# A change to a kernel

A Trainium2 kernel in raw Bass. Each change is traced through the code before it is run; then its result is given, and at the end why.

## The inputs

From the reference program:

~~~python
kernel_name = 'mk_audio_tower_d1_tok_audfeat512_r4_9bf9b0'
~~~

The reference program's inputs, by name, type and shape:

~~~text
x: float32 [32, 256, 64]
L0_tok_kernel: float32 [9, 64, 128]
L0_tok_bias: float32 [128]
L0_attn_in_proj_w: float32 [128, 644]
L0_attn_conv_w: float32 [384, 1, 4]
L0_attn_conv_b: float32 [384]
L0_attn_dt_bias: float32 [4]
L0_attn_A_log: float32 [4]
L0_attn_D_skip: float32 [4]
L0_attn_norm_w: float32 [256]
L0_attn_out_proj_w: float32 [256, 128]
L0_ffn_ln_in_g: float32 [128]
L0_ffn_ln_in_b: float32 [128]
L0_ffn_router_w: float32 [128, 16]
L0_ffn_router_b: float32 [16]
L0_ffn_ew1: float32 [16, 128, 512]
L0_ffn_eb1: float32 [16, 512]
L0_ffn_ew2: float32 [16, 512, 128]
L0_ffn_eb2: float32 [16, 128]
L0_ffn_sw1: float32 [128, 256]
L0_ffn_sb1: float32 [256]
L0_ffn_sw2: float32 [256, 128]
L0_ffn_sb2: float32 [128]
L0_ffn_ff_ln_g: float32 [128]
L0_ffn_ff_ln_b: float32 [128]
L0_ffn_ff_w1: float32 [128, 512]
L0_ffn_ff_b1: float32 [512]
L0_ffn_ff_w2: float32 [512, 128]
L0_ffn_ff_b2: float32 [128]
~~~

## The kernel

This version passes the check below. Parts that the changes do not touch are left out, as marked.

~~~python
import concourse.bass as bass
from concourse import mybir
from collections import namedtuple
from contextlib import ExitStack
Unit = namedtuple("Unit", "u n q")
def skewed(eng, body, units, turns=2):
    def unit(i, c):
        return Unit(turns * i + c, i + c // turns, c % turns)
    body(unit(0, 0), None, None)
    body(unit(0, 1), unit(0, 0), None)
    for c in range(turns):
        body(unit(0, c + 2), unit(0, c + 1), unit(0, c))
    rounds = (units - 2) // turns
    with eng.Fori(1, rounds) as i:
        for c in range(turns):
            body(unit(i, c + 2), unit(i, c + 1), unit(i, c))
    for c in range(rounds * turns, units - 2):
        body(unit(0, c + 2), unit(0, c + 1), unit(0, c))
    body(None, unit(0, units - 1), unit(0, units - 2))
    body(None, None, unit(0, units - 1))
def streamed(eng, step, units, turns=2):
    def unit(i, c):
        return Unit(turns * i + c, i + c // turns, c % turns)
    for c in range(turns):
        step(unit(0, c))
    with eng.Fori(1, units // turns) as i:
        for c in range(turns):
            step(unit(i, c))
    for c in range(units // turns * turns, units):
        step(unit(0, c))
# ... lines 31 to 48 left out
def later(eng, counter, value):
    if not isinstance(value, int) or value > 0:
        eng.wait_ge(counter, value)
def audio_tower(nc, x2, tok_kernel, tok_bias, in_proj, conv_w, conv_b, dt_bias, A_log, D_skip, norm_w,
# ... lines 53 to 56 left out
    i32 = mybir.dt.int32
    ALU = mybir.AluOpType
    ACT = mybir.ActivationFunctionType
    AX = mybir.AxisListType
    ds = bass.ds
    SEQS, LIN, CIN, TAPS = 32, 256, 64, 9
    L = LIN - TAPS + 1
    F = 128
    CH = L // 2
    UNITS = SEQS // 2
    NCH = 2 * SEQS
    UT = 2 * L
    NH, HD, NS = 4, 64, 64
    DI = NH * HD
    KC = 4
    PADL = KC - 1
    E, DH, DSH = 16, 512, 256
    NF = DH // 128
    TEMP = 0.7
    EPS = 1e-5
    TOK_EPS = 1e-7
# ... lines 78 to 92 stand in the diff
    ctx = ExitStack()
    with ctx:
        def sb(name, shape, dt=fp32):
            return ctx.enter_context(nc.sbuf_tensor(name, shape, dt))
        def sem(name):
            return ctx.enter_context(nc.semaphore(name))
# ... lines 99 to 129 left out
        tri = sb("tri", [CH, CH], bf16)
        ones_sq = sb("ones_sq", [CH, 128], bf16)
        rev_iota = sb("rev_iota", [128, E])
        region = sb("region", [128, E])
# ... lines 134 to 137 left out
        m1 = sb("m1", [CH, NCH])
        m2 = sb("m2", [CH, NCH])
        VAL = sb("VAL", [CH, 2, NCH])
        TABLE = sb("TABLE", [1, 4 * 128], i32)
        TAIL = sb("TAIL", [1, E], i32)
# ... lines 143 to 148 left out
        zero_src = sb("zero_src", [128, F + 1])
        idx = [sb(f"idx{q}", [128, 16], i32) for q in range(2)]
        seen = sb("seen", [CH, E])
        seen16 = sb("seen16", [CH, E], bf16)
        Hb = sb("Hb", [CH, NCH * F])
        MOE = sb("MOE", [CH, UNITS * 512])
        LG = sb("LG", [CH, NCH * E])
# ... lines 156 to 159 left out
        def take(parts, *shape):
            n = 1
            for k in shape:
                n *= k
            v = arena[0:parts, pos[0]:pos[0] + n]
            pos[0] += n
            assert pos[0] <= ARENA, pos[0]
            if len(shape) == 2:
                v = v.rearrange("p (a b) -> p a b", b=shape[1])
            if len(shape) == 3:
                v = v.rearrange("p (a b c) -> p a b c", b=shape[1], c=shape[2])
            return v
# ... lines 172 to 248 left out
        x_st = [take(128, 4, 2, F + 1) for _ in range(NXS)]
        choosing_at = pos[0]
        key = take(CH, 8, E)
        oh = take(CH, 8, 2, E)
        lg2 = take(CH, 8, E)
        slot = take(CH, 8, E)
        pick = take(CH, 16, E)
        k1 = take(CH, 8)
        slot_f = take(CH, 16)
        newly = take(CH, E)
        mask = take(CH, 4 * E).bitcast(bf16)
# ... lines 260 to 273 left out
        pos[0] = 0
        w1 = take(128, E * EW)
# ... lines 276 to 287 stand in the diff
        fh = take(CH, 4, F)
        fhT = take(128, UT)
        FH = take(128, NF, UT)
        rest = [take(CH, 4 * F) for _ in range(2)]
        h_st = take(CH, 4 * F)
        outb = [take(CH, 4 * F) for _ in range(2)]
        rest2 = take(CH, 4 * F)
        psum = ctx.enter_context(nc.psum_tensor("psum", [128, 8, 512], fp32))
# ... lines 296 to 301 left out
        ld_x = [sem(f"ld_x{n}") for n in range(XPARTS)]
        ld_tok = sem("ld_tok")
        ld_ssm = sem("ld_ssm")
        ld_ffn = sem("ld_ffn")
        zeros_ready = sem("zeros_ready")
        pool_step = sem("pool_step")
        dve_step = sem("dve_step")
        pool_turns = sem("pool_turns")
        bands_ready = sem("bands_ready")
        squares_ready = sem("squares_ready")
        row_squares_ready = sem("row_squares_ready")
        windows_ready = sem("windows_ready")
        wsq_ready = sem("wsq_ready")
        wnorm_ready = sem("wnorm_ready")
        folded = sem("folded")
        hi_ready = sem("hi_ready")
        a_ready = sem("a_ready")
# ... lines 319 to 321 left out
        with nc.Block() as block:
            @block.sync
            def _(sp):
# ... lines 325 to 329 left out
                sp.dma_start(tokw[0:64, 0:5, :], kw[:, 0:TAPS:2, :]).then_inc(ld_tok, 16)
                sp.dma_start(tokw[64:128, 0:4, :], kw[:, 1:TAPS:2, :]).then_inc(ld_tok, 16)
                sp.dma_start(tokb[:, :], rows(tok_bias, CH)).then_inc(ld_tok, 16)
                for dst, src in ((w_in, in_proj), (cw, rows(conv_w, 128)), (cb[:, :], conv_b),
# ... lines 334 to 337 left out
                    with nc.allow_non_contiguous_dma(reason="small vectors"):
                        sp.dma_start(dst, src).then_inc(ld_ssm, 16)
# ... lines 340 to 352 stand in the diff
                nc.gpsimd.memset(diag2, 0.0)
                nc.gpsimd.memset(tri[:, :], 0.0)
                link(pool, pool_step, nc.gpsimd.iota(iota_i, pattern=[[-1, E]], base=E, channel_multiplier=0))
                nc.gpsimd.tensor_copy(rev_iota[:, :], iota_i)
                link(pool, pool_step, nc.gpsimd.iota(iota_r, pattern=[[CAP, E]], base=0, channel_multiplier=0))
                nc.gpsimd.tensor_copy(region[:, :], iota_r)
# ... lines 359 to 391 left out
            def _(act):
# ... lines 393 to 403 left out
            def _(pe):
# ... lines 405 to 415 left out
            def _(dve):
# ... lines 417 to 452 left out
        names = ("x_in0 x_in1 xT_psum hn_hi_ready xT_ready conv_done tanh_done biased h_ready "
# ... lines 454 to 457 left out
                 "spare_filled st_zeroed ve8_ready rs8_ready xst_ready aff_ready hhT_psum hhT_ready lg_psum "
                 "lg_ready up_psum up_used ffn_scaled down_psum moe_ready staged mask_ready ranks_psum "
                 "slots_ready idx_ready seen_ready total_psum tail_ready entry_ready entry_psum "
                 "diff_ready gate_ready wload tails_filled")
        s = {n: sem("a_" + n) for n in names.split()}
        S = namedtuple("S", s)(**s)
# ... lines 464 to 473 stand in the diff
            x2t = x2.rearrange("(n p) c -> p n c", p=128)
            @block.sync
            def _(sp):
                def load(u):
                    later(sp, S.xT_psum, u - 1)
                    sp.dma_start(xin[u % 2], x2t[:, 4 * u:4 * u + 4, :]).then_inc(x_in[u % 2], 16)
                load(0)
                load(1)
                for dst, src in ((lng[:, :], ln_g), (lnb[:, :], ln_b), (rw[:, :], router_w),
# ... lines 483 to 488 left out
                    with nc.allow_non_contiguous_dma(reason="small vectors"):
                        sp.dma_start(dst, src).then_inc(ld_ffn, 16)
                sp.wait_ge(zeros_ready, 1)
# ... lines 492 to 494 left out
                for u in range(2, UNITS):
                    load(u)
                sp.wait_ge(S.po_used, UNITS)
                w1v = w1.rearrange("p (e h) -> p e h", e=E)
                sp.dma_start(w1v[:, :, 0:DH], ew1.rearrange("e d h -> d e h")).then_inc(S.wload, 16)
                sp.dma_start(w1v[:, :, DH + NF:EW], rows(eb2.rearrange("e f -> (e f)"), 128)
                             .rearrange("p o (e f) -> p (o e) f", f=F)).then_inc(S.wload, 16)
# ... lines 502 to 507 stand in the diff
            def _(pe):
                def product(o, stationary, moving, start, stop):
# ... lines 510 to 521 stand in the diff
                    last.then_inc(S.xT_psum, 1)
                def conv(a, b):
                    pe.wait_ge(S.xT_ready, a + 1)
                    if b is not None:
                        pe.wait_ge(S.dtu_ready, b + 1)
                    for j in range(4):
                        t0 = LIN * (j // 2) + CH * (j % 2)
                        for k in range(5):
                            p = 128 if k < 4 else 64
                            last = nc.tensor.matmul(psum[0:CH, 1, j * F:(j + 1) * F],
# ... lines 532 to 541 stand in the diff
                    last.then_inc(S.hnT_psum, 1)
                def dt_projection(b, t):
# ... lines 544 to 550 stand in the diff
                                       [v[:, j // 2, t0:t0 + CH] for v in hnT2[b % 2]],
                                       [v[:, 516:644] for v in w_in2], True, True)
# ... lines 553 to 578 left out
                def x_rows(b):
                    pe.wait_ge(S.ip_used, 5 * b + 3)
                    later(pe, S.scan_done, 2 * b)
                    for j in range(4):
                        for k in range(2):
                            col = j * DI + k * 128
# ... lines 585 to 601 left out
                def decays(c, n):
# ... lines 603 to 608 left out
                    for h in range(NH):
                        for k in range(2):
                            col = (h % 2) * L + k * CH
# ... lines 612 to 630 left out
                def output(c):
# ... lines 632 to 640 left out
                    for j in range(4):
                        last = nc.tensor.matmul(psum[0:CH, 4, 480 + j:481 + j],
# ... lines 643 to 662 stand in the diff
                    last.then_inc(S.lg_psum, 1)
                def shared_up(d, b):
# ... lines 665 to 668 left out
                    for k in range(2):
                        nc.tensor.matmul(psum[:, 2 + k, 0:UT], w_s1[:, k * 128:(k + 1) * 128], hhT,
                                         start=True, stop=True).then_inc(S.up_psum, 1)
                def shared_down(d, a, b):
# ... lines 673 to 676 left out
                        pe.wait_ge(S.tanh_done, a + 1)
                    elif b is not None:
# ... lines 679 to 722 stand in the diff
                for n in range(4):
                    last = nc.tensor.transpose(psum[0:1, 1, n * 128:(n + 1) * 128], entry[:, n:n + 1],
# ... lines 725 to 727 left out
            def _(act):
                def x_copy(a):
                    act.wait_ge(S.xT_psum, a + 1)
                    later(act, S.conv_done, a)
                    nc.scalar.activation(xT, psum[:, 0, :], ACT.Copy).then_inc(S.xT_ready, 1)
                def tanh(a):
                    act.wait_ge(S.conv_done, a + 1)
                    later(act, S.biased, a)
                    for j in range(4):
                        last = nc.scalar.activation(v_t[:, j * F:(j + 1) * F], psum[0:CH, 1, j * F:(j + 1) * F],
                                                    ACT.Tanh, scale=scale[:, 4 * a + j:4 * a + j + 1])
                    last.then_inc(S.tanh_done, 1)
                def relu(a):
                    act.wait_ge(S.biased, a + 1)
                    nc.scalar.activation(Hb[:, rows_of(a)], v_b, ACT.Relu).then_inc(S.h_ready, 1)
# ... lines 743 to 748 left out
                def silu(b, k):
# ... lines 750 to 754 left out
                    if what == "z":
                        nc.scalar.activation(Z[b % 2][:, part, :], i, ACT.Silu).then_inc(S.ip_used, 1)
# ... lines 757 to 769 left out
                def hhT_copy(d):
                    if d == 0:
                        act.wait_ge(ld_ffn, 16 * 15)
                    act.wait_ge(S.hhT_psum, d + 1)
                    nc.scalar.activation(hhT, psum[:, 0, 0:UT], ACT.Identity, scale=lng[:, 0:1],
                                         bias=lnb[:, 0:1]).then_inc(S.hhT_ready, 1)
                def stage(d):
# ... lines 777 to 783 stand in the diff
                def shared_silu(d):
                    later(act, S.down_psum, d)
                    for k in range(2):
                        act.wait_ge(S.up_psum, 2 * d + k + 1)
                        nc.scalar.activation(SH[:, k, :], psum[:, 2 + k, 0:UT], ACT.Silu,
                                             bias=b_s1[:, k:k + 1]).then_inc(S.up_used, 1)
                def residual_input(d):
                    act.wait_ge(S.aff_ready, d + 1)
                    for j in range(4):
                        h = Hb[:, 4 * F * d + j * F:4 * F * d + (j + 1) * F]
                        nc.scalar.activation(h, h, ACT.Identity, scale=r1p[:, 4 * d + j:4 * d + j + 1],
# ... lines 795 to 806 stand in the diff
                    if c is not None: square(c, 1)
# ... lines 808 to 821 stand in the diff
                def add_bias(a):
                    pool.wait_ge(S.tanh_done, a + 1)
                    later(pool, S.h_ready, a)
                    nc.gpsimd.tensor_tensor(v_b.rearrange("p (j f) -> p j f", f=F),
                                            v_t.rearrange("p (j f) -> p j f", f=F),
                                            tokb[:, :].unsqueeze(1).broadcast_to([CH, 4, F]),
# ... lines 828 to 855 left out
                def rs8_of(c):
                    pool.wait_ge(S.ve8_ready, c + 1)
# ... lines 858 to 886 stand in the diff
            def _(dve):
                V = nc.vector
                def own(ins):
                    link(dve, S.dve_link, ins)
                def hn_rest(a):
                    dve.wait_ge(S.hn_hi_ready, a + 1)
                    V.tensor_tensor(hnT2[a % 2][1][:, :, PADL:],
                                    psum[:, 0, 0:UT].rearrange("p (b t) -> p b t", b=2),
                                    hnT2[a % 2][0][:, :, PADL:].bitcast(fp32),
                                    ALU.subtract).then_inc(S.hnT_ready, 1)
# ... lines 897 to 913 left out
                def dt_first(b):
                    dve.wait_ge(S.pd_ready, b + 1)
                    ins = V.tensor_tensor(uu.rearrange("p (j h) -> p j h", h=NH),
                                          psum[0:CH, 1, :].rearrange("p (j n) -> p j n", n=128)
                                          [:, :, 124:128],
                                          dtb[:, :].unsqueeze(1).broadcast_to([CH, 4, NH]), ALU.add)
                    ins.then_inc(S.dtu_ready, 1)
                    dve.wait_ge(S.dtu_ready, b + 1)
                    later(dve, S.exp_ready, b)
                    V.scalar_tensor_tensor(nab, uu, -1.0, uu, ALU.mult, ALU.min)\
                        .then_inc(S.nab_ready, 1)
# ... lines 925 to 947 left out
                def scans(c, n):
                    w = 2 * c + n
                    dve.wait_ge(S.pb_ready, w + 1)
                    for g in range(2):
                        V.tensor_tensor_scan(
                            L0.rearrange("p h t -> p (h t)")[:, g * 2 * L:(g + 1) * 2 * L],
                            psum[0:CH, 5 + g, 0:2 * L], diag2.rearrange("p h t -> p (h t)"),
                            0.0, ALU.mult, ALU.add)
                    for h in range(NH):
                        col = (h % 2) * L + CH
                        last = V.tensor_tensor_scan(L1[:, h, :], psum[0:CH, 5 + h // 2, col:col + CH],
                                                    ident[0:CH, 0:CH], 0.0, ALU.mult, ALU.add)
                    last.then_inc(S.scan_done, 1)
                def decayed_scores(c, n):
                    w = 2 * c + n
                    dve.wait_ge(S.scan_done, w + 1)
                    dve.wait_ge(S.g_ready, w + 1)
                    later(dve, S.y_psum, w)
                    V.tensor_tensor(M0, L0, psum[0:CH, 4, 0:L].unsqueeze(1).broadcast_to([CH, NH, L]),
                                    ALU.mult)
                    V.tensor_tensor(M1, L1, psum[0:CH, 4, L:L + CH].unsqueeze(1)
                                    .broadcast_to([CH, NH, CH]), ALU.mult).then_inc(S.m_ready, 1)
# ... lines 970 to 979 left out
                def sum_squares(c):
                    dve.wait_ge(S.sq_ready, 2 * c + 2)
                    V.tensor_tensor(Sq[:, 0, :], Sq[:, 0, :], Sq[:, 1, :], ALU.add)\
                        .then_inc(S.sq_summed, 1)
                def mean_squares(c):
                    dve.wait_ge(S.pr_ready, c + 1)
                    V.tensor_scalar(ms, psum[0:CH, 4, 480:484], 1.0 / DI, EPS, ALU.mult, ALU.add)\
                        .then_inc(S.ms_ready, 1)
                def residual(c):
                    dve.wait_ge(S.rr_ready, c + 1)
                    dve.wait_ge(S.po_ready, c + 1)
                    for j in range(4):
                        row = Hb[:, 4 * F * c + j * F:4 * F * c + (j + 1) * F]
                        last = V.scalar_tensor_tensor(row, psum[0:CH, 7, j * F:(j + 1) * F],
                                                      rr[:, j:j + 1], row, ALU.mult, ALU.add)
                    last.then_inc(S.po_used, 1)
                def new_stats(c):
# ... lines 997 to 1010 left out
                def normed(d):
                    dve.wait_ge(S.rs8_ready, d + 1)
                    if d >= NXS:
                        dve.wait_ge(scattered[d % NXS], 128 * (d // NXS))
# ... lines 1015 to 1023 left out
                def logits(d):
                    dve.wait_ge(S.lg_psum, d + 1)
                    V.tensor_tensor(LG[:, 4 * E * d:4 * E * (d + 1)].rearrange("p (j e) -> p j e", e=E),
                                    psum[0:CH, 0, 0:4 * E].rearrange("p (j e) -> p j e", e=E),
                                    rb[:, :].unsqueeze(1).broadcast_to([CH, 4, E]),
                                    ALU.add).then_inc(S.lg_ready, 1)
                def shared_out(d):
                    dve.wait_ge(S.down_psum, d + 1)
                    V.tensor_tensor(MOE[:, rows_of(d)].rearrange("p (j f) -> p j f", f=F),
# ... lines 1033 to 1076 stand in the diff
                for t in range(STEPS):
                    a, b, c, d = at(t, 0), at(t, 1), at(t, 2), at(t, 3)
                    if t == 3:
                        dve.wait_ge(ld_ffn, 16 * 15)
# ... lines 1081 to 1103 stand in the diff
                own(V.tensor_scalar(t0_, cnt, (BLK - 1) / 2.0, 1.0 / BLK, ALU.add, ALU.mult))
                own(V.tensor_scalar(t1_, t0_, 8388608.0, None, ALU.add))
                own(V.tensor_scalar(blocks, t1_, -8388608.0, None, ALU.add))
                V.tensor_scalar(rows_over, blocks, -float(BLK), float(CAP), ALU.mult, ALU.add)
                own(V.tensor_tensor_scan(cumP, blocks, blocks, 0.0, ALU.add, ALU.max))
                own(V.tensor_tensor(le, cumP.unsqueeze(1).broadcast_to([128, 2, E]),
# ... lines 1110 to 1118 left out
                V.tensor_tensor(gsum, m2[:, :], m1[:, :], ALU.subtract).then_inc(S.diff_ready, 1)
# ... lines 1120 to 1127 left out
        def stepper(eng, counter):
            at = [0]
            def begin(done):
                at[0] = done
            def step(ins):
                at[0] = at[0] + 1
                ins.then_inc(counter, 1)
# ... lines 1135 to 1154 stand in the diff
                    if c:
                        at = pe.value_load(TABLE[0:1, ds(c.u + EOFF, 1)], min_val=0, max_val=(E - 1) * EW)
                    if b:
                        pe.wait_ge(X.w1_ready, b.u + 1)
                        pe.wait_ge(X.hT_ready, b.u + 1)
# ... lines 1160 to 1166 stand in the diff
                        pe.wait_ge(x_here[a.q], 16 * (a.n + 1))
                        later(pe, X.hT_ready, a.u - 1)
                        nc.tensor.transpose(psum[:, a.q % 2, 0:BLK], xb[a.q][:, 0:F], ident[:, :])\
                            .then_inc(X.xT_psum, 1)
                    if c:
                        pe.wait_ge(X.eh_ready, c.u + 1)
                        later(pe, X.yo_ready, c.u - 1)
                        for k in range(NF):
                            last = nc.tensor.matmul(psum[:, 4 + c.q % 2, 0:F],
                                                    EHT[c.q % 2][:, k * 128:(k + 1) * 128],
# ... lines 1177 to 1183 stand in the diff
                    act.wait_ge(X.up_psum, t.u + 1)
                    later(act, X.down_psum, t.u - 1)
# ... lines 1186 to 1209 stand in the diff
                    if t:
# ... lines 1211 to 1229 stand in the diff
        y_here = (D.y0, D.y1)
        stored = (D.st0, D.st1)
        with nc.Block() as block:
            outv = out.rearrange("(g p) f -> p g f", p=CH)
            @block.sync
            def _(sp):
                yv = y_tokens.rearrange("(p r) f -> p r f", p=CH)
                def load(u):
# ... lines 1238 to 1241 left out
                def store(u):
                    sp.wait_ge(D.out_ready, u.u + 1)
# ... lines 1244 to 1248 left out
                for q in range(2):
                    sp.wait_ge(stored[q], 32 * (UNITS // 2))
            @block.gpsimd
            def _(pool):
                own_begin, own = stepper(pool, D.own)
                def body(a, b, c):
# ... lines 1255 to 1271 left out
            def _(dve):
# ... lines 1273 to 1303 left out
                def final(c):
                    dve.wait_ge(D.down_psum, c.u + 1)
# ... lines 1306 to 1391 left out
~~~

## The check

Each version is built for the chip and then run in the instruction-level simulator with its race detector on. The run must end, and the outputs must be finite and agree with the reference within bounds. A version can fail by a data race, a semaphore race, a deadlock, NaN or inf, wrong values, a read of memory that it has not written, or a refusal by the build. The simulator fills memory that was never written with NaN and refuses most reads of bytes that still belong to an earlier tile. The race detector takes semaphore waits and drains, with what follows from them, as order. Queue order serves between TensorE's matmuls and transposes, except in the row-tile case below; on another engine it does not order a compute instruction's write after an earlier compute instruction's read, whatever the distance. It also counts as data races, when nothing orders them, two engines on one PSUM bank and 32-partition quadrant, reads included; two matmuls from different row tiles of one tiling mode into one bank and quadrant; and two Pool instructions in which different Q7 cores both read or both write the same 16 partitions, the cores being counted from each operand's start partition. A wait on an engine's compute instruction covers its earlier compute instructions. Most reads of SBUF or PSUM bytes last written under another tensor's name are refused, padding included.

## Change 1, to the kernel above

~~~diff
--- before.py
+++ after.py
@@ -78,15 +78,15 @@
     LAM = 1.0 / (1.0 + TOK_EPS)
     T = SEQS * L
     BLK = 128
-    NBLK = (2 * T) // BLK + E
-    NBLK += NBLK % 2
+    NBLK = (2 * T) // BLK + E - 1
     CAP = (T // BLK + 1) * BLK
     SPARE = E + 1
     SLOTS = E * CAP + SPARE * BLK
-    NO_ROW = float(1 << 20)
+    NO_ROW = 1 << 20
     EXP1 = 2.718281828459045
-    PAIRS = UNITS // 2
-    NXS = 5
+    NXS = 4
+    GROUPS = [range(max(2 * m - 1, 0), min(2 * m + 1, UNITS)) for m in range(UNITS // 2 + 1)]
+    ROUTE_AT = [min(2 * m + 4, UNITS + 3) for m in range(UNITS // 2 + 1)]
     EW = DH + NF + F
     x_slots = nc.dram_tensor("x_slots", (SLOTS, F + 1), fp32, kind="Internal").ap()
     y_tokens = nc.dram_tensor("y_tokens", (CH * 2 * NCH, F), fp32, kind="Internal").ap()
@@ -276,12 +276,11 @@
         w2 = take(128, E * EW)
         assert pos[0] <= routed_at
         pos[0] = routed_at
-        xb = [take(128, F + 1) for _ in range(4)]
-        y_row = [take(128, 1).bitcast(i32) for _ in range(4)]
+        xb = [take(128, F + 1) for _ in range(8)]
         hT = [take(128, F) for _ in range(2)]
         w1_blk = [take(128, EW) for _ in range(4)]
         EHT = [take(128, DH) for _ in range(2)]
-        YO = [take(128, F) for _ in range(4)]
+        YO = [take(128, F) for _ in range(8)]
         pos[0] = 0
         GY = [take(CH, 8, F) for _ in range(2)]
         mo = [take(CH, 4, F) for _ in range(2)]
@@ -340,13 +339,13 @@
             @block.gpsimd
             def _(pool):
                 nc.gpsimd.memset(zero_src[:, 0:F], 0.0)
-                nc.gpsimd.memset(zero_src[:, F:F + 1], NO_ROW).then_inc(zeros_ready, 1)
+                nc.gpsimd.memset(zero_src[:, F:F + 1].bitcast(i32), NO_ROW).then_inc(zeros_ready, 1)
                 nc.gpsimd.memset(minus_half[:, :], -0.5)
                 nc.gpsimd.memset(euler[:, :], EXP1)
                 nc.gpsimd.memset(eps_row[:, :], EPS)
                 nc.gpsimd.memset(ones_col[:, :], 1.0)
                 for q in range(2):
-                    nc.gpsimd.memset(idx[q][:, :], 1 << 20)
+                    nc.gpsimd.memset(idx[q][:, :], NO_ROW)
                 nc.gpsimd.memset(ones_sq[:, :], 1.0)
                 nc.gpsimd.memset(band, 1.0)
                 nc.gpsimd.memset(ident[:, :], 0.0)
@@ -464,10 +463,15 @@
         x_in = (S.x_in0, S.x_in1)
         scattered = [sem(f"scattered{q}") for q in range(NXS)]
         chunks = (("z", 0, 3), ("x", 0, 2), ("x", 1, 2), ("z", 1, 3), ("bc", 2, 3))
-        SCAT = 5
-        STEPS = UNITS + SCAT + 1
+        STEPS = UNITS + 6
         def at(t, lag):
             return t - lag if 0 <= t - lag < UNITS else None
+        def routed(t):
+            return ROUTE_AT.index(t) if t in ROUTE_AT else None
+        def routed_before(t):
+            return len([m for m in ROUTE_AT if m < t])
+        def group_of(u):
+            return (u + 1) // 2
         def rows_of(u):
             return slice(4 * F * u, 4 * F * (u + 1))
         with nc.Block() as block:
@@ -502,6 +506,11 @@
                 for e in range(E):
                     sp.dma_start(w2[:, e * EW:e * EW + DH].rearrange("p (c d) -> p c d", d=F),
                                  ew2[e].rearrange("(c p) d -> p c d", p=128)).then_inc(S.wload, 16)
+                sp.wait_ge(S.tail_ready, 1)
+                for e in range(E):
+                    to = sp.value_load(TAIL[0:1, e:e + 1], min_val=0, max_val=E * CAP - BLK)
+                    sp.dma_start(x_slots[ds(to, BLK), :], zero_src[:, :]).then_inc(S.tails_filled, 16)
+                sp.wait_ge(S.tails_filled, 16 * E)
                 sp.wait_ge(S.spare_filled, 16 * SPARE)
                 sp.wait_ge(S.wload, 16 * (E + 2))
             @block.tensor
@@ -510,12 +519,9 @@
                     nc.tensor.matmul(o, stationary[0], moving[0], start=start, stop=False)
                     nc.tensor.matmul(o, stationary[0], moving[1], start=False, stop=False)
                     return nc.tensor.matmul(o, stationary[1], moving[0], start=False, stop=stop)
-                def x_transposes(a, d):
+                def x_transposes(a):
                     pe.wait_ge(x_in[a % 2], 16 * (a // 2 + 1))
-                    if d is not None:
-                        pe.wait_ge(S.hhT_ready, d + 1)
-                    else:
-                        later(pe, S.hnT_ready, a)
+                    later(pe, S.hnT_ready, a)
                     for j in range(4):
                         last = nc.tensor.transpose(psum[:, 0, j * 128:(j + 1) * 128], xin[a % 2][:, j, :],
                                                    ident[:, :])
@@ -532,10 +538,11 @@
                                                     xT[0:p, t0 + 2 * k:t0 + 2 * k + CH], tokw[0:p, k, :],
                                                     start=(k == 0), stop=(k == 4))
                     last.then_inc(S.conv_done, 1)
-                def hn_transposes(a, d):
+                def hn_transposes(a, d, t):
                     pe.wait_ge(S.hn_ready, a + 1)
                     if d is not None:
                         pe.wait_ge(S.lg_ready, d + 1)
+                    later(pe, S.slots_ready, routed_before(t + 1))
                     for j in range(4):
                         last = nc.tensor.transpose(psum[:, 0, j * CH:(j + 1) * CH], hn[:, j, :],
                                                    ident[0:CH, 0:CH])
@@ -544,7 +551,6 @@
                     pe.wait_ge(S.hnT_ready, b + 1)
                     pe.wait_ge(S.tanh_done, b + 1)
                     later(pe, S.moe_ready, t - 3)
-                    later(pe, S.slots_ready, (t - 3) // 2)
                     for j in range(4):
                         t0 = PADL + CH * (j % 2)
                         last = product(psum[0:CH, 1, 128 * j:128 * j + 128],
@@ -643,20 +649,22 @@
                                                 Sq[:, 0, j * CH:(j + 1) * CH], ones_col[:, :],
                                                 start=True, stop=True)
                     last.then_inc(S.pr_ready, 1)
-                def hh_transposes(d, t):
+                def hh_transposes(d, a, t):
                     pe.wait_ge(S.xst_ready, d + 1)
-                    later(pe, S.hnT_ready, min(t, UNITS))
-                    later(pe, S.lg_ready, d)
+                    if a is not None:
+                        pe.wait_ge(S.xT_ready, a + 1)
+                    else:
+                        pe.wait_ge(S.hnT_ready, UNITS)
+                        pe.wait_ge(S.lg_ready, d)
+                        pe.wait_ge(S.slots_ready, routed_before(t))
                     for j in range(4):
                         last = nc.tensor.transpose(psum[:, 0, j * CH:(j + 1) * CH],
                                                    x_st[d % NXS][0:CH, j, 0, 0:F], ident[0:CH, 0:CH])
                     last.then_inc(S.hhT_psum, 1)
-                def logits(d, a):
+                def logits(d):
                     if d == 0:
                         pe.wait_ge(ld_ffn, 16 * 15)
                     pe.wait_ge(S.hhT_ready, d + 1)
-                    if a is not None:
-                        pe.wait_ge(S.xT_ready, a + 1)
                     for j in range(4):
                         last = nc.tensor.matmul(psum[0:CH, 0, j * E:(j + 1) * E],
                                                 hhT[:, j * CH:(j + 1) * CH], rw[:, :], start=True, stop=True)
@@ -679,44 +687,47 @@
                         pe.wait_ge(S.dtu_ready, b + 1)
                     else:
                         later(pe, S.moe_ready, d)
-                        later(pe, S.slots_ready, d // 2)
                     for j in range(4):
                         for k in range(2):
                             last = nc.tensor.matmul(psum[0:CH, 1, j * F:(j + 1) * F],
                                                     SH[:, k, j * CH:(j + 1) * CH], w_s2[:, k, :],
                                                     start=(k == 0), stop=(k == 1))
                     last.then_inc(S.down_psum, 1)
-                def ranks(n):
-                    pe.wait_ge(S.mask_ready, n + 1)
-                    pe.wait_ge(S.moe_ready, 2 * n + 2)
-                    later(pe, S.seen_ready, n)
-                    nc.tensor.matmul(psum[0:CH, 1, 0:8 * E], tri[:, :], mask, start=True, stop=False)
-                    for g in range(1, 8):
-                        nc.tensor.matmul(psum[0:CH, 1, g * E:8 * E], ones_sq[:, 0:CH],
-                                         mask[:, 0:(8 - g) * E], start=False, stop=False)
-                    nc.tensor.matmul(psum[0:CH, 1, 0:8 * E].rearrange("p (g e) -> p g e", e=E),
-                                     ones_sq[:, 0:CH], seen16[:, :].unsqueeze(1).broadcast_to([CH, 8, E]),
+                def ranks(m):
+                    pe.wait_ge(S.mask_ready, m + 1)
+                    later(pe, S.seen_ready, m)
+                    later(pe, S.lg_ready, GROUPS[m][-1] + 1)
+                    n = 4 * len(GROUPS[m])
+                    o = psum[0:CH, 0, 128:128 + n * E]
+                    nc.tensor.matmul(o, tri[:, :], mask[:, 0:n * E], start=True, stop=False)
+                    for g in range(1, n):
+                        nc.tensor.matmul(o[:, g * E:n * E], ones_sq[:, 0:CH], mask[:, 0:(n - g) * E],
+                                         start=False, stop=False)
+                    nc.tensor.matmul(o.rearrange("p (g e) -> p g e", e=E),
+                                     ones_sq[:, 0:CH], seen16[:, :].unsqueeze(1).broadcast_to([CH, n, E]),
                                      start=False, stop=True).then_inc(S.ranks_psum, 1)
                 for t in range(STEPS):
                     a, b, c, d = at(t, 0), at(t, 1), at(t, 2), at(t, 3)
+                    m = routed(t)
                     if c is not None: scores(c, 0); decays(c, 0)
-                    if d is not None: hh_transposes(d, t)
                     if b is not None: dt_projection(b, t); projection(b, 0, None)
-                    if a is not None: x_transposes(a, d)
+                    if a is not None: x_transposes(a)
                     if b is not None: projection(b, 1, d)
-                    if d is not None: logits(d, a)
                     if a is not None: conv(a, b)
+                    if d is not None: hh_transposes(d, a, t)
                     if c is not None: mix(c, 0); scores(c, 1); decays(c, 1)
+                    if d is not None: logits(d)
+                    if m is not None: ranks(m)
                     if b is not None: projection(b, 2, None); projection(b, 3, None); x_rows(b)
                     if d is not None: shared_up(d, b)
                     if c is not None: mix(c, 1)
                     if b is not None: projection(b, 4, d)
                     if c is not None: output(c)
                     if d is not None: shared_down(d, a, b)
-                    if a is not None: hn_transposes(a, d)
-                    if d is not None and d % 2: ranks(d // 2)
-                pe.wait_ge(S.seen_ready, PAIRS)
+                    if a is not None: hn_transposes(a, d, t)
+                pe.wait_ge(S.seen_ready, len(GROUPS))
                 pe.wait_ge(S.lg_ready, UNITS)
+                pe.wait_ge(S.moe_ready, UNITS)
                 nc.tensor.matmul(psum[:, 0, 0:E], ones_sq[:, :], seen16[:, :], start=True, stop=True)\
                     .then_inc(S.total_psum, 1)
                 pe.wait_ge(S.entry_ready, 1)
@@ -777,7 +788,7 @@
                     act.wait_ge(S.xst_ready, d + 1)
                     if d < NXS:
                         act.wait_ge(S.st_zeroed, d + 1)
-                    nc.scalar.activation(x_st[d % NXS][0:CH, :, :, F].rearrange("p j k -> p (j k)"),
+                    nc.scalar.activation(x_st[d % NXS][0:CH, :, :, F].bitcast(i32).rearrange("p j k -> p (j k)"),
                                          row_ids[:, 8 * d:8 * d + 8], ACT.Copy)
                     nc.scalar.activation(x_st[d % NXS][0:CH, :, 1, 0:F], x_st[d % NXS][0:CH, :, 0, 0:F],
                                          ACT.Copy).then_inc(S.staged, 1)
@@ -795,12 +806,13 @@
                                              bias=nmr[:, 4 * d + j:4 * d + j + 1])
                 for t in range(STEPS):
                     a, b, c, d = at(t, 0), at(t, 1), at(t, 2), at(t, 3)
-                    if d is not None: hhT_copy(d)
                     if b is not None: silu(b, 0)
                     if a is not None: x_copy(a)
                     if b is not None: silu(b, 1)
                     if d is not None: stage(d)
-                    if a is not None: tanh(a); relu(a)
+                    if a is not None: tanh(a)
+                    if d is not None: hhT_copy(d)
+                    if a is not None: relu(a)
                     if c is not None: square(c, 0)
                     if b is not None: silu(b, 2); silu(b, 3)
                     if d is not None: shared_silu(d)
@@ -808,14 +820,9 @@
                     if b is not None: silu(b, 4)
                     if d is not None: residual_input(d)
                     if a is not None: hnT_copy(a)
-                act.wait_ge(S.tail_ready, 1)
-                for e in range(E):
-                    to = act.value_load(TAIL[0:1, e:e + 1], min_val=0, max_val=E * CAP - BLK)
-                    act.dma_start(x_slots[ds(to, BLK), :], zero_src[:, :]).then_inc(S.tails_filled, 16)
                 act.wait_ge(S.diff_ready, 1)
                 nc.scalar.activation(LG[:, :], LG[:, :], ACT.Exp, scale=1.0 / TEMP)
                 nc.scalar.activation(e2, gsum, ACT.Exp, scale=1.0 / TEMP).then_inc(S.gate_ready, 1)
-                act.wait_ge(S.tails_filled, 16 * E)
             @block.gpsimd
             def _(pool):
                 last_slot = pool.to_reg(SLOTS - 1)
@@ -858,29 +865,30 @@
                     nc.gpsimd.tensor_tensor(rs8[:, :], ve8[:, :], minus_half[0:CH, 0:8], ALU.pow)\
                         .then_inc(S.rs8_ready, 1)
                 def scatter(u, js):
+                    g = group_of(u)
                     if js[0] == 0:
-                        pool.wait_ge(S.idx_ready, u // 2 + 1)
+                        pool.wait_ge(S.idx_ready, g + 1)
                         pool.sem_inc(pool_turns)
                         pool.wait_ge(S.staged, u + 1)
                         pool.sem_inc(pool_turns)
                     for j in js:
                         for k in range(2):
-                            col = 8 * (u % 2) + 2 * j + k
+                            col = 8 * (u - GROUPS[g][0]) + 2 * j + k
                             nc.gpsimd.indirect_dma_start(
                                 out=x_slots, out_offset=bass.IndirectOffsetOnAxis(
-                                    ap=idx[u // 2 % 2][:, col:col + 1], axis=0),
+                                    ap=idx[g % 2][:, col:col + 1], axis=0),
                                 in_=x_st[u % NXS][:, j, k, :], in_offset=None,
                                 bounds_check=last_slot, oob_is_err=False).then_inc(scattered[u % NXS], 16)
                 for t in range(STEPS):
-                    a, b, c, u = at(t, 0), at(t, 1), at(t, 2), at(t, SCAT + 1)
+                    a, b, c, u, v = at(t, 0), at(t, 1), at(t, 2), at(t, 5), at(t, 6)
                     if b is not None: exp_of(b)
-                    if u is not None: scatter(u, (0, 1))
+                    if v is not None: scatter(v, (2, 3))
                     if a is not None: add_bias(a)
                     if c is not None: gate(c, 0)
                     if b is not None: decay_of(b)
                     if a is not None: rstd_of(a)
                     if c is not None: gate(c, 1); rr_of(c); rs8_of(c)
-                    if u is not None: scatter(u, (2, 3))
+                    if u is not None: scatter(u, (0, 1))
                 for q in range(NXS):
                     pool.wait_ge(scattered[q], 128 * len(range(q, UNITS, NXS)))
             @block.vector
@@ -1033,44 +1041,48 @@
                                     psum[0:CH, 1, :].rearrange("p (j f) -> p j f", f=F),
                                     b_s2[:, :].unsqueeze(1).broadcast_to([CH, 4, F]), ALU.add)\
                         .then_inc(S.moe_ready, 1)
-                over_e = lambda v: v.unsqueeze(2).broadcast_to([CH, 8, E])
-                each_g = lambda v: v.unsqueeze(1).broadcast_to([CH, 8, E])
-                def choose(n):
-                    g = slice(8 * n, 8 * n + 8)
-                    lg = LG[:, 8 * E * n:8 * E * (n + 1)].rearrange("p (g e) -> p g e", e=E)
-                    rev = each_g(rev_iota[0:CH, :])
-                    dve.wait_ge(S.lg_ready, 2 * n + 2)
+                def choose(m):
+                    n = 4 * len(GROUPS[m])
+                    g = slice(4 * GROUPS[m][0], 4 * GROUPS[m][0] + n)
+                    over_e = lambda v: v.unsqueeze(2).broadcast_to([CH, n, E])
+                    rev = rev_iota[0:CH, :].unsqueeze(1).broadcast_to([CH, n, E])
+                    lg = LG[:, g.start * E:g.stop * E].rearrange("p (g e) -> p g e", e=E)
+                    first, second = oh[:, 0:n, 0, :], oh[:, 0:n, 1, :]
+                    kk, ll, kx = key[:, 0:n, :], lg2[:, 0:n, :], k1[:, 0:n]
+                    dve.wait_ge(S.lg_ready, GROUPS[m][-1] + 1)
                     own(V.tensor_reduce(m1[:, g], lg, AX.X, ALU.max))
-                    own(V.tensor_tensor(key, lg, over_e(m1[:, g]), ALU.is_equal))
-                    own(V.tensor_tensor(key, key, rev, ALU.mult))
-                    own(V.tensor_reduce(k1, key, AX.X, ALU.max))
-                    own(V.tensor_tensor(oh[:, :, 0, :], rev, over_e(k1), ALU.is_equal))
-                    own(V.scalar_tensor_tensor(lg2, oh[:, :, 0, :], -3.0e38, lg, ALU.mult, ALU.add))
-                    own(V.tensor_reduce(m2[:, g], lg2, AX.X, ALU.max))
-                    own(V.tensor_tensor(key, lg2, over_e(m2[:, g]), ALU.is_equal))
-                    own(V.tensor_tensor(key, key, rev, ALU.mult))
-                    own(V.tensor_reduce(k1, key, AX.X, ALU.max))
-                    own(V.tensor_tensor(oh[:, :, 1, :], rev, over_e(k1), ALU.is_equal))
-                    V.tensor_tensor(mask.rearrange("p (g e) -> p g e", e=E), oh[:, :, 0, :],
-                                    oh[:, :, 1, :], ALU.add).then_inc(S.mask_ready, 1)
-                def slots(n):
-                    dve.wait_ge(S.ranks_psum, n + 1)
-                    V.tensor_tensor(slot, psum[0:CH, 1, 0:8 * E].rearrange("p (g e) -> p g e", e=E),
-                                    each_g(region[0:CH, :]), ALU.add).then_inc(S.slots_ready, 1)
-                    own(V.tensor_reduce(newly, oh.rearrange("p g k e -> p e (g k)"), AX.X, ALU.add))
+                    own(V.tensor_tensor(kk, lg, over_e(m1[:, g]), ALU.is_equal))
+                    own(V.tensor_tensor(kk, kk, rev, ALU.mult))
+                    own(V.tensor_reduce(kx, kk, AX.X, ALU.max))
+                    own(V.tensor_tensor(first, rev, over_e(kx), ALU.is_equal))
+                    own(V.scalar_tensor_tensor(ll, first, -3.0e38, lg, ALU.mult, ALU.add))
+                    own(V.tensor_reduce(m2[:, g], ll, AX.X, ALU.max))
+                    own(V.tensor_tensor(kk, ll, over_e(m2[:, g]), ALU.is_equal))
+                    own(V.tensor_tensor(kk, kk, rev, ALU.mult))
+                    own(V.tensor_reduce(kx, kk, AX.X, ALU.max))
+                    own(V.tensor_tensor(second, rev, over_e(kx), ALU.is_equal))
+                    V.tensor_tensor(mask[:, 0:n * E].rearrange("p (g e) -> p g e", e=E), first, second,
+                                    ALU.add).then_inc(S.mask_ready, 1)
+                def slots(m):
+                    n = 4 * len(GROUPS[m])
+                    dve.wait_ge(S.ranks_psum, m + 1)
+                    V.tensor_tensor(slot[:, 0:n, :],
+                                    psum[0:CH, 0, 128:128 + n * E].rearrange("p (g e) -> p g e", e=E),
+                                    region[0:CH, :].unsqueeze(1).broadcast_to([CH, n, E]), ALU.add)\
+                        .then_inc(S.slots_ready, 1)
+                    own(V.tensor_reduce(newly, oh[:, 0:n, :, :].rearrange("p g k e -> p e (g k)"), AX.X,
+                                        ALU.add))
                     V.tensor_tensor(seen16[:, :], seen[:, :], newly, ALU.add).then_inc(S.seen_ready, 1)
                     own(V.tensor_tensor(seen[:, :], seen[:, :], newly, ALU.add))
-                def rows_to(n):
-                    dve.wait_ge(S.slots_ready, n + 1)
+                    dve.wait_ge(S.slots_ready, m + 1)
                     for k in range(2):
-                        last = V.tensor_tensor(pick.rearrange("p (g k) e -> p g k e", k=2)[:, :, k, :],
-                                               oh[:, :, k, :], slot, ALU.mult)
+                        last = V.tensor_tensor(pick[:, 0:2 * n, :].rearrange("p (g k) e -> p g k e", k=2)[:, :, k, :],
+                                               oh[:, 0:n, k, :], slot[:, 0:n, :], ALU.mult)
                     own(last)
-                    own(V.tensor_reduce(slot_f, pick, AX.X, ALU.add))
-                    for u in (2 * n - 4, 2 * n - 3):
-                        if u >= 0:
-                            dve.wait_ge(scattered[u % NXS], 128 * (u // NXS + 1))
-                    V.tensor_copy(idx[n % 2][0:CH, :], slot_f).then_inc(S.idx_ready, 1)
+                    own(V.tensor_reduce(slot_f[:, 0:2 * n], pick[:, 0:2 * n, :], AX.X, ALU.add))
+                    for u in (GROUPS[m - 2] if m > 1 else ()):
+                        dve.wait_ge(scattered[u % NXS], 128 * (u // NXS + 1))
+                    V.tensor_copy(idx[m % 2][0:CH, 0:2 * n], slot_f[:, 0:2 * n]).then_inc(S.idx_ready, 1)
                 for q in range(NXS):
                     V.memset(x_st[q].rearrange("p j k f -> p (j k f)")[96:128, :], 0.0)\
                         .then_inc(S.st_zeroed, 1)
@@ -1081,23 +1093,24 @@
                         V.tensor_scalar(b_s2[:, :], b_s2[:, :], 0.25, None, ALU.mult)
                         V.tensor_scalar(w_s2[:, :, :], w_s2[:, :, :], 0.25, None, ALU.mult)\
                             .then_inc(S.ffn_scaled, 1)
+                    m = routed(t)
+                    if c is not None: scans(c, 0)
+                    if b is not None: dt_first(b)
+                    if c is not None: decayed_scores(c, 0)
                     if d is not None: normed(d)
-                    if b is not None: dt_first(b)
-                    if c is not None: scans(c, 0); decayed_scores(c, 0)
                     if b is not None: dt_rest(b)
-                    if t - 4 in range(1, UNITS, 2): rows_to((t - 4) // 2)
+                    if m is not None: choose(m)
                     if c is not None: skip_add(c, 0); scans(c, 1); decayed_scores(c, 1)
                     if a is not None: stats(a)
                     if d is not None: logits(d)
+                    if m is not None: slots(m)
                     if c is not None: skip_add(c, 1)
                     if a is not None: norm(a)
                     if b is not None: x_scale(b)
-                    if d is not None and d % 2: choose(d // 2)
-                    if c is not None: sum_squares(c); mean_squares(c)
+                    if c is not None: sum_squares(c); mean_squares(c); residual(c)
                     if d is not None: shared_out(d)
                     if a is not None: hn_rest(a)
-                    if c is not None: residual(c); new_stats(c)
-                    if d is not None and d % 2: slots(d // 2)
+                    if c is not None: new_stats(c)
                 dve.wait_ge(S.total_psum, 1)
                 own(V.tensor_copy(cnt, psum[:, 0, 0:E]))
                 V.tensor_tensor(TAIL[:, :], cnt[0:1, :], region[0:1, :], ALU.add).then_inc(S.tail_ready, 1)
@@ -1135,20 +1148,18 @@
                 eng.wait_ge(counter, at[0])
             return begin, step
         XROW, EOFF = 0, 2 * 128
-        names = ("xb0 xb1 xb2 xb3 xT_psum hT_ready w1_ready up_psum eh_ready down_psum yo_ready "
-                 "row_ready yst0 yst1 yst2 yst3")
+        names = "xT_psum hT_ready w1_ready up_psum eh_ready down_psum yo_ready"
         X = namedtuple("X", names)(*[sem("x_" + n) for n in names.split()])
-        x_here = (X.xb0, X.xb1, X.xb2, X.xb3)
-        y_stored = (X.yst0, X.yst1, X.yst2, X.yst3)
+        x_here = [sem(f"x_here{q}") for q in range(8)]
+        y_stored = [sem(f"y_stored{q}") for q in range(8)]
         with nc.Block() as block:
             @block.sync
             def _(sp):
                 def load(t):
                     row = sp.value_load(TABLE[0:1, ds(t.u + XROW, 1)], min_val=0, max_val=SLOTS - BLK)
-                    later(sp, X.xT_psum, t.u - 3)
-                    later(sp, X.row_ready, t.u - 3)
+                    later(sp, y_stored[t.q], 16 * t.n)
                     sp.dma_start(xb[t.q], x_slots[ds(row, BLK), :]).then_inc(x_here[t.q], 16)
-                streamed(sp, load, NBLK, 4)
+                streamed(sp, load, NBLK, 8)
             @block.tensor
             def _(pe):
                 def body(a, b, c):
@@ -1160,7 +1171,7 @@
                         later(pe, X.eh_ready, b.u - 1)
                         for k in range(NF):
                             last = nc.tensor.matmul(psum[:, 2 + b.q % 2, k * 128:(k + 1) * 128],
-                                                    w1_blk[b.q][:, k * 128:(k + 1) * 128], hT[b.q % 2],
+                                                    w1_blk[b.q % 4][:, k * 128:(k + 1) * 128], hT[b.q % 2],
                                                     start=True, stop=True)
                         last.then_inc(X.up_psum, 1)
                     if a:
@@ -1177,7 +1188,7 @@
                                                     w2[:, ds(at + k * F, F)], start=(k == 0),
                                                     stop=(k == NF - 1))
                         last.then_inc(X.down_psum, 1)
-                skewed(pe, body, NBLK, 4)
+                skewed(pe, body, NBLK, 8)
             @block.scalar
             def _(act):
                 def act_up(t):
@@ -1186,24 +1197,22 @@
                     for k in range(NF):
                         last = nc.scalar.activation(EHT[t.q % 2][:, k * 128:(k + 1) * 128],
                                                     psum[:, 2 + t.q % 2, k * 128:(k + 1) * 128],
-                                                    ACT.Silu, bias=w1_blk[t.q][:, DH + k:DH + k + 1])
+                                                    ACT.Silu, bias=w1_blk[t.q % 4][:, DH + k:DH + k + 1])
                     last.then_inc(X.eh_ready, 1)
-                streamed(act, act_up, NBLK, 4)
+                streamed(act, act_up, NBLK, 8)
             @block.gpsimd
             def _(pool):
                 last_row = pool.to_reg(CH * 2 * NCH - 1)
                 def scatter(t):
-                    pool.wait_ge(X.row_ready, t.u + 1)
-                    pool.sem_inc(pool_turns)
                     pool.wait_ge(X.yo_ready, t.u + 1)
                     pool.sem_inc(pool_turns)
                     nc.gpsimd.indirect_dma_start(
-                        out=y_tokens, out_offset=bass.IndirectOffsetOnAxis(ap=y_row[t.q], axis=0),
+                        out=y_tokens, out_offset=bass.IndirectOffsetOnAxis(ap=xb[t.q][:, F:F + 1].bitcast(i32), axis=0),
                         in_=YO[t.q], in_offset=None, bounds_check=last_row, oob_is_err=False)\
                         .then_inc(y_stored[t.q], 16)
-                streamed(pool, scatter, NBLK, 4)
-                for q in range(4):
-                    pool.wait_ge(y_stored[q], 16 * (NBLK // 4))
+                streamed(pool, scatter, NBLK, 8)
+                for q in range(8):
+                    pool.wait_ge(y_stored[q], 16 * len(range(q, NBLK, 8)))
             @block.vector
             def _(dve):
                 def body(t, _, c):
@@ -1211,19 +1220,17 @@
                         at = dve.value_load(TABLE[0:1, ds(t.u + EOFF, 1)], min_val=0, max_val=(E - 1) * EW)
                         later(dve, X.eh_ready, t.u - 3)
                         later(dve, X.yo_ready, t.u - 3)
-                        nc.vector.tensor_copy(w1_blk[t.q], w1[:, ds(at, EW)]).then_inc(X.w1_ready, 1)
+                        nc.vector.tensor_copy(w1_blk[t.q % 4], w1[:, ds(at, EW)]).then_inc(X.w1_ready, 1)
                         dve.wait_ge(X.xT_psum, t.u + 1)
                         later(dve, X.up_psum, t.u - 1)
                         nc.vector.tensor_scalar(hT[t.q % 2], psum[:, t.q % 2, 0:BLK], lng[:, 0:1],
                                                 lnb[:, 0:1], ALU.mult, ALU.add).then_inc(X.hT_ready, 1)
-                        later(dve, y_stored[t.q], 16 * t.n)
-                        nc.vector.tensor_copy(y_row[t.q], xb[t.q][:, F:F + 1]).then_inc(X.row_ready, 1)
                     if c:
                         dve.wait_ge(X.down_psum, c.u + 1)
                         later(dve, y_stored[c.q], 16 * c.n)
                         nc.vector.tensor_tensor(YO[c.q], psum[:, 4 + c.q % 2, 0:F],
-                                                w1_blk[c.q][:, DH + NF:EW], ALU.add).then_inc(X.yo_ready, 1)
-                skewed(dve, body, NBLK, 4)
+                                                w1_blk[c.q % 4][:, DH + NF:EW], ALU.add).then_inc(X.yo_ready, 1)
+                skewed(dve, body, NBLK, 8)
         names = ("y0 y1 h_ready mixed ve_ready rs_ready fh_ready fhT_psum fhT_ready "
                  "up_psum up_used down_psum rest_ready out_ready st0 st1 own dve_own")
         D = namedtuple("D", names)(*[sem("d_" + n) for n in names.split()])
~~~

### Trace

1. The diff in order.
 - Constants: NBLK 140→139, NO_ROW becomes an int, NXS 5→4, GROUPS/ROUTE_AT replace pairs.
 - Arena: xb and YO 4→8, y_row gone.
 - First block: memsets of `zero_src` as i32 and of `idx`.
 - Helpers: STEPS, `routed`, `routed_before`, `group_of`.
 - SP: tail fills moved here from ACT.
 - PE: new waits in x, hn and hh transposes; waits dropped from dt_projection, logits and shared_down; `ranks(m)` moved from bank 1 to bank 0, columns 128 up; new issue order.
 - ACT: row ids written as i32; `hhT_copy` after `tanh`.
 - Pool: scatter by group, halves at lags 5 and 6.
 - DVE: choose/slots by group, `rows_to` merged, new order.
 - Expert block: turns 8, semaphore lists, xb's last column as scatter index, `w1_blk[q % 4]`.

2. NBLK. T=32·248=7936, so 2T/128=124. Is 139 enough blocks? The sum of 16 ceilings is at most (15872+16·127)/128=139.9, so 139. At least 124 are real, leaving at most 15 spare against SPARE=17. It covers the worst case.

3. `skewed` with 139 units and 8 turns: rounds=137//8=17. The prologue issues units 0..9, Fori i=1..16 reaches unit 8·16+9=137, the remainder c=136 issues 138, and the tail drains 137 and 138. `streamed`: 17 rounds give 0..135, then 136..138. Final Pool waits are 16·18 for q=0..2 and 16·17 for the rest. Counts match.

4. Row ids as i32. NO_ROW=1048576 exceeds both bounds: SLOTS−1=131199 and 15871. A copy into an i32 view converts row values below 2^24 exactly. The (j k) merge has a uniform step of 129. In experts, xb's last column holds those bits, and the transpose reads only 0:F. Tail rows carry NO_ROW and are dropped. The values hold.

5. Expert buffer reuse. Load u+8 waits `y_stored[t.q]` ≥ 16·n. Scatter u waits `yo_ready`, which follows down, eh, up, hT and the transpose of u. Thus both readers of xb[q] have ended. YO[q] waits on the same semaphore. `w1_blk` of u−4 is free by `eh_ready` ≥ u−3 and `yo_ready` ≥ u−3; 8i+c keeps u%4 equal to q%4. PSUM banks alternate with the u−1 waits intact. Can two loads be in flight on one `x_here[q]`? The second needs the first's scatter finished, so no.

6. Space. xb+YO add 516+512 floats and y_row drops 4, a net 1024. One x_st less frees 1032. ARENA and `routed_at` are on omitted lines, so no total can be formed. Semaphores rise by 7 in X and fall by one in `scattered`; the total is not printed.

7. Group schedule. GROUPS: [0], [1,2], ... [13,14], [15]. ROUTE_AT: 4,6,...,18,19. STEPS=22: the u lag 5 ends at t=20, v lag 6 at t=21. `group_of(15)`=8, column 0. Unit 1: group 1, columns 0..7; unit 2: columns 8..15. Units match columns.

8. x_st reuse. `normed(d)` at t=d+3 waits `scattered[d%4]` ≥ 128·(d//4), hence both halves of unit d−4. The (2,3) half issues on Pool at t=(d−4)+6=d+2, the preceding step. For d=4 that is t=6, before DVE's t=7. `idx[m%2]` waits on GROUPS[m−2]; at m=8 unit 12 went at t=18, before t=19. No cycle.

9. Deadlock around the new order. At t=4 PE's `hh_transposes(1)` needs `xst_ready` 2. DVE first runs scans(c,0), dt_first and decayed_scores(c,0), whose PE inputs were issued earlier in the step. conv needs `dtu_ready`, issued before normed. `hn_transposes` needs `slots_ready` 1, and slots(0) precedes norm(a) on DVE. ranks needs the mask from choose, placed before. No cycle appears in the printed lines.

10. Bank 0 within one step, t=4: a=4, d=1, m=0. PE: x_transposes(4), ACT x_copy; hh_transposes(1) after `xT_ready` 5; ACT hhT_copy; logits(1) after `hhT_ready` 2 writes `psum[0:CH, 0, 0:64]` and raises `lg_psum` to 2. Directly after comes ranks(0), with `o = psum[0:CH, 0, 128:128 + n * E]`, columns 128..191 of the same bank.

11. Is DVE's evacuation of logits(1) over before ranks(0) writes? DVE `logits(d)` waits `S.lg_psum, d + 1`, reads `psum[0:CH, 0, 0:4 * E]` and raises `lg_ready` to 2. The waits in ranks(0) are:
 - `mask_ready` ≥ 1. choose(0) raises it, and on DVE choose(m) is issued before logits(d), so it covers nothing of logits(1).
 - `later(pe, S.seen_ready, 0)`, which emits nothing.
 - `later(pe, S.lg_ready, GROUPS[m][-1] + 1)`, which is 1. Unit 0's read met that at t=3.
 No wait asks for `lg_ready` ≥ 2. DVE's read of bank 0, quadrants 0..3, is therefore unordered with the PE writes into the same bank and quadrants. Disjoint columns do not help: the Trainium skill's PSUM page says a TensorE write and a VectorE read in one bank × quadrant collide whether or not the bytes coincide, and asks for guarding by bank.

12. Middle trip, m=3, t=10, d=7: ranks waits `lg_ready` ≥ 7 (group [5,6]), `mask_ready` ≥ 4 and `seen_ready` ≥ 3. logits(7) on DVE gives 8. `seen_ready` 3 belongs to t=8. The gap recurs. Last, m=8, t=19, d=None: `lg_ready` ≥ 16 covers unit 15, so this trip is clean. m=0..7 are exposed.

13. Could another path order them in reverse, DVE after PE? DVE logits(1) waits only for `lg_psum` 2, raised by the logits matmul before ranks. Its order against ranks comes only at slots(0), after the read. Neither direction is closed.

14. Remaining bank 0 users: the next hn_transposes waits `lg_ready` d+1 and `slots_ready`; x_transposes waits `hnT_ready`, which follows slots on DVE. At t=19 hh_transposes is absent. The final total waits on `seen_ready`, `lg_ready` and `moe_ready`. These close.

15. Weighing: the counts, routing arithmetic and expert recycling hold as far as printed. The one fault found is a PSUM bank conflict between PE's ranks(m) and DVE's logits(d), present by construction in eight steps and first at t=4. The expected report is a data race on bank 0.

Verdict before the run: it fails with a data race (chance of passing: 5 in 100).

### Result

The version failed with a data race.

~~~text
PsumBankConflict: PSUM bank conflict (core 0): DVE READ(psum) and the earlier PE WRITE(psum) both use PSUM bank 0, partitions 0-31, and nothing orders them: the earlier instruction is PE instruction #508 and engine DVE is only synchronized with PE instructions through #503.
Prior Instruction I-1134 :  PE Matmult out=[dt.float32@psum_set+128:[[4096, 124], [1, 64]]] in=[dt.bfloat16@seen16_set:[[16, 124], [0, 4], [1, 16]], dt.bfloat16@ones_sq_set:[[128, 124], [1, 124]]] start_tensor_calc=False stop_tensor_calc=True tile_size=(128, 128) tile_position=(0, 0)  update:S[a_ranks_psum]++1
Current Instruction I-5515 : DVE TensorTensor wait:S[a_lg_psum]>=2 out=[dt.float32@LG_set+64:[[1024, 124], [1, 64]]] in=[dt.float32@psum_set:[[4096, 124], [1, 64]], dt.float32@rb_set:[[16, 124], [0, 4], [1, 16]]] op=AluOpType.add  update:S[a_lg_ready]++1
~~~

## Trying a fix

Step 11 found this: I-5515 is `logits(1)`, released by `a_lg_psum` ≥ 2, at PE #503. #508 ends `ranks(0)`'s five matmuls. The wait for `lg_ready` must follow the route step: `min(ROUTE_AT[m] - 2, UNITS)`, in `ranks`, where all exposed trips pass.

~~~diff
--- before.py
+++ after.py
@@ -697,5 +697,5 @@
                     pe.wait_ge(S.mask_ready, m + 1)
                     later(pe, S.seen_ready, m)
-                    later(pe, S.lg_ready, GROUPS[m][-1] + 1)
+                    pe.wait_ge(S.lg_ready, min(ROUTE_AT[m] - 2, UNITS))
                     n = 4 * len(GROUPS[m])
                     o = psum[0:CH, 0, 128:128 + n * E]
~~~

For m=0 to 7 the wait now asks for `d + 1`, and for m=8 it stays 16, so DVE's read of bank 0 precedes `ranks`. Before `logits(d)`, DVE needs only PE work issued ahead of `ranks`: `mix(c, 0)`, `scores(c, 1)` and `decays(c, 1)`; no printed cycle results. A second fault after t=4, in the weight loads, tail fills or expert loop, remains possible because this run stopped early. Chance of passing: 77 in 100.

The patched version passed the check.

The passing run bears out the wait: in all eight exposed steps `ranks` now follows that step's logits read, in simulation (not run on a chip). This cures the fault; it gives up the overlap of PE's `ranks`, and of what is queued behind it, with that read. The forecast's list is incomplete: DVE also runs `scans(c, 0)`, `dt_first(b)` and `decayed_scores(c, 0)` first, which likely need `decays(c, 0)`, `dt_projection(b, t)` and `scores(c, 0)`, and its `logits(d)` waits for PE's own `logits(d)`. PE issues all of these ahead of `ranks`.

## Why change 1 failed

The deciding rule is one bank × quadrant for two engines at a time, whatever the columns; it stands in the Trainium skill's PSUM page and in the message. Before the change, `ranks` wrote bank 1 behind `moe_ready` ≥ 2n+2, apart from the logits in bank 0. By that page an actual overlap on a chip raises PSUM_COLLISION and the read mostly returns wrong data; not run there.

The trace in hindsight. The forecast was right. Step 11 decided it, with step 10 naming the two column ranges. Step 12's eight exposed trips, m=0..7, recount correctly: d=2m+1, while the failing version asks only for `lg_ready` 2m+1; the message shows only the first. Step 6 left ARENA, `routed_at` and the semaphore total open, as they rest on left-out lines. The patched version leaves those parts unchanged, so they fit the build. Its pass also supports steps 7 to 9 and 14 in the simulator, for the orders it kept.

To carry over. When a PSUM result moves into a bank that another result shares, list every other engine's access, read or write, to the same bank and 32-partition quadrants, and check that waits or drains order each of them before or after the new accesses; disjoint columns and a wait for an older unit's read do not serve.
